# Graph network: attention layers, edge network and mean aggregation over 3125 nodes

A Trainium2 kernel in raw Bass, and a series of changes to it. Each change is traced through the code, then its result is given.

The kernel runs a graph network over 3125 nodes and 100000 edges, with the nodes in T = 25 tiles of P = 125 partitions. In each of the L0 = 4 attention layers, gathered edge rows arrive in `rows` in chunks of eight slots per receiver; Vector forms the scores with a running maximum, Scalar takes `Exp`, and Tensor sums the weighted rows in `acc_ps`. Beside this, Vector builds one-hot rows in `onehot` and Tensor adds them into `cnt_ps`; Scalar copies a finished tile to `cb`, Tensor transposes it into `ctT_ps`, and Scalar stores it through `ctT` into `cnt_d`. When the dense flag is 1, later passes gather rows of `cnt_d` into the ring `cring`. Every engine has its own queue, and semaphores counted per chunk, tile or pass order them, several of which Vector seeds before the layer loop.

## The inputs

The reference program's inputs, by name, type and shape:

~~~text
x: float32 [3125, 64]
src: int32 [100000]
dst: int32 [100000]
edge_attr_64: float32 [100000, 64]
L0_gnn_Ws: float32 [4, 64, 256]
L0_gnn_attn_l: float32 [4, 4, 64]
L0_gnn_attn_r: float32 [4, 4, 64]
L0_gnn_gat_bias: float32 [4, 256]
L0_gnn_h_bias: float32 [64]
L1_gnn_msg_W1: float32 [192, 128]
L1_gnn_msg_b1: float32 [128]
L1_gnn_msg_W2: float32 [128, 64]
L1_gnn_msg_b2: float32 [64]
L1_gnn_node_W1: float32 [128, 128]
L1_gnn_node_b1: float32 [128]
L1_gnn_node_W2: float32 [128, 64]
L1_gnn_node_b2: float32 [64]
L1_gnn_ln_scale: float32 [64]
L1_gnn_ln_offset: float32 [64]
L2_gnn_Wl: float32 [3, 64, 64]
L2_gnn_Wr: float32 [3, 64, 64]
L2_gnn_b: float32 [3, 64]
L2_gnn_gamma: float32 [3, 64]
L2_gnn_beta: float32 [3, 64]
L2_gnn_Wp: float32 [64, 192]
L2_gnn_bp: float32 [64]
L3_gnn_W: float32 [64, 64]
L3_gnn_b: float32 [64]
~~~

## The kernel

This version passes the check below. Parts that the changes do not touch are left out, as marked.

~~~python
from contextlib import ExitStack
import numpy as np
import concourse.bass as bass
from concourse import mybir
from concourse.alu_op_type import AluOpType as ALU
f32 = mybir.dt.float32
bf16 = mybir.dt.bfloat16
f16 = mybir.dt.float16
i32 = mybir.dt.int32
ACT = mybir.ActivationFunctionType
AX = mybir.AxisListType
N, E, D = 3125, 100000, 64
P = 125
T = N // P
GT = 5
NG = T // GT
ROWLEN = P
NROW = E // ROWLEN
HALF = NROW // 2
BLK = 4
NBLK = E // BLK
CH = 8
BPC = CH // BLK
HEADS = 4
L0, L2 = 4, 3
HID = 128
KEYCAP = 4095
KEYMUL = 4096
FAR = -1.0e30
MAXG = E // CH + (E // P) // CH + 3 * T + 2
AW = HEADS * (D + 1)
ROW0 = D + 1 + HEADS + 1
WIN = 784
WT, WP = 7, 112
BANK = 512
EXACT = 2048
RING = 5
PASSES = L2 + 1
def build(nc, x_in, src_in, dst_in, attr_in, W0, al0, ar0, gb0, hb0, mW1, mb1, mW2, mb2, nW1, nb1,
          nW2, nb2, lnS, lnO, Wl2, Wr2, b2_, gam2, bet2, Wp2, bp2, W3, b3, out):
    ctx = ExitStack()
    with ctx:
        def sb(name, shape, dt=f32):
            return ctx.enter_context(nc.sbuf_tensor(name, shape, dt))
        def pb(name, shape):
            return ctx.enter_context(nc.psum_tensor(name, shape, f32))
        def sem(name):
            return ctx.enter_context(nc.semaphore(name))
        def dram(name, shape, dt=f32):
            return nc.dram_tensor(name, shape, dt, kind="Internal").ap()
# ... lines 51 to 57 left out
        hist_d = dram("hist_d", [64 * 64, 1])
        cnt_d = dram("cnt_d", [L0 * WIN, N], f16)
        invd_d = dram("invd_d", [N])
        ident = sb("ident", [128, 128])
        ones = sb("ones", [1, 128])
        tail_end = sb("tail_end", [1, 1], i32)
        nodeid = sb("nodeid", [P, T])
        nodeid_i = sb("nodeid_i", [P, T], i32)
        iota8 = sb("iota8", [P, CH])
        iota8_i = sb("iota8_i", [P, CH], i32)
        iota64 = sb("iota64", [P, 64], f16)
        iota64_i = sb("iota64_i", [P, 64], i32)
        step3 = sb("step3", [P, 3])
        padrow = sb("padrow", [1, HID + 1 + HEADS + 1])
        ident16 = sb("ident16", [128, 128], f16)
        zeros16 = sb("zeros16", [P, BANK], f16)
        dense_i = sb("dense_i", [1, 1], i32)
        arena = sb("arena", [128, 23620])
        at = {"first": 0, "sums": 0}
        def share(part, parts, shape, dt=f32):
            words = int(np.prod(shape)) if dt in (f32, i32) else (int(np.prod(shape)) + 1) // 2
            lo = at[part]
            at[part] = lo + words
            assert at[part] <= 23620, (part, at[part])
            v = arena[0:parts, lo:lo + words]
            v = v if dt == f32 else v.bitcast(dt)[:, 0:int(np.prod(shape))]
            names = ["a", "b", "c"][:len(shape)]
            if len(shape) > 1:
                v = v.rearrange(f"p ({' '.join(names)}) -> p {' '.join(names)}", **dict(zip(names, shape)))
            return v
        firsts_i = share("first", 1, [NROW], i32)
        firsts = share("first", 1, [NROW])
        firsts_b = share("first", P, [NROW])
        wide = share("first", P, [T * HID])
        kcount = sb("kcount", [P, T])
        krow = sb("krow", [P, T])
        krow_i = sb("krow_i", [P, T], i32)
        start_i = sb("start_i", [P, T], i32)
        end_i = sb("end_i", [P, T], i32)
        pf = [sb(f"pf{i}", [P, T]) for i in range(6)]
        pi = [sb(f"pi{i}", [P, T], i32) for i in range(4)]
        keys_b = sb("keys_b", [P, N])
# ... lines 100 to 123 left out
        rstd = sb("rstd", [P, T])
        tab = sb("tab", [P, T, HID + 1])
        er = sb("er", [P, T, HEADS])
        tr5 = sb("tr5", [128, GT, P])
        idx = sb("idx", [P, 2, CH + BPC], i32)
        rows = sb("rows", [P, 2, CH, HID + 1])
        zz = sb("zz", [P, CH + 1, HEADS])
        pz = sb("pz", [P, CH + 1, HEADS])
        pe = sb("pe", [P, CH + 1, HEADS])
        mnew = sb("mnew", [P, HEADS])
        acc = sb("acc", [P, HEADS, D + 1])
        prod = share("first", P, [CH, HEADS, D + 1])
        rsave = sb("rsave", [P, HEADS])
        ids8 = sb("ids8", [P, CH])
        wofs = sb("wofs", [P, 1])
        iota_w_i = share("first", P, [WIN], i32)
        iota_w = share("first", P, [WIN], f16)
        onehot = share("first", P, [CH, WIN], f16)
# ... lines 142 to 164 left out
        OHC = NROW // T
# ... lines 166 to 202 left out
        WL = sb("WL", [D, L0 + 1, 2 * HEADS])
# ... lines 204 to 207 left out
        ps = pb("ps", [128, 8 * BANK])
        def bank(b, parts=128, n=1):
            return ps[0:parts, b * BANK:(b + n) * BANK]
        firsts_ps = bank(0, P, 2).rearrange("p (b c) -> p b c", b=2)[:, :, 0:HALF]
# ... lines 212 to 345 left out
        MAXC = MAXG - 1
        def wait_reg(eng, sem_, value):
            eng.wait_ge(sem_, value).then_inc(s_gate, 1)
        def is_dense(eng):
            return eng.value_load(dense_i[0:1, 0:1], min_val=0, max_val=1)
        def chunk_range(eng, t):
            lo = eng.value_load(cs_i[0:1, bass.ds(t, 1)], min_val=0, max_val=MAXC)
            hi = eng.value_load(cs_i[0:1, bass.ds(t + 1, 1)], min_val=1, max_val=MAXC)
            return lo, hi
        def chunk_count(eng):
            return eng.value_load(cs_i[0:1, T:T + 1], min_val=2, max_val=MAXC)
        block = ctx.enter_context(nc.Block())
        @block.sync
        def _(eng):
            with nc.allow_non_contiguous_dma("the receivers of every 125th edge, and node records"):
                eng.dma_start(firsts_i[:, :], dst_in.rearrange("(k m) -> m k", m=ROWLEN)[0:1, :])\
# ... lines 362 to 413 left out
                with eng.Fori(0, pairs) as n:
                    for b in range(2):
# ... lines 416 to 419 left out
                        eng.wait_ge(s_recst[b], (n + 1) * 16).then_inc(s_recfree, 1)
                def load_index(c, b):
                    eng.dma_start(idx[:, b, :], rec_d[bass.ds(c, 1)].rearrange("o p c -> (o p) c"))\
                       .then_inc(s_idx[b], 16)
                def relay_pass(k, landed, per_chunk):
                    with eng.Fori(0, pairs) as n:
                        following = eng.snap((n + 1) % pairs)
                        for b in range(2):
                            eng.wait_ge(landed[b], (k * pairs + n + 1) * 16 * per_chunk).then_inc(s_rows, 1)
                            load_index(following * 2 + b, b)
# ... lines 430 to 435 left out
                eng.dma_start(hist_d.rearrange("(a b) o -> a (b o)", b=64), hist[:, :]).then_inc(s_histst, 16)
                eng.wait_ge(s_invd, 1)
                eng.dma_start(invd_d.rearrange("(t p) -> p t", p=P), invd[:, :]).then_inc(s_invst, 16)
                eng.wait_ge(s_invst, 16)
# ... lines 440 to 450 left out
        def _(eng):
# ... lines 452 to 493 left out
            with eng.Fori(0, pairs) as n:
                for b in range(2):
                    wait_reg(eng, s_bix, n * 2 + b + 1)
                    for j in range(BPC):
                        eng.indirect_dma_start(out=raw_src[:, b, j * BLK:(j + 1) * BLK], out_offset=None, in_=src_blocks,
                                               in_offset=bass.IndirectOffsetOnAxis(ap=blk_ix[:, b, j:j + 1], axis=0))\
                           .then_inc(s_raw[b], 16)
            def scatter_table(table, width, k):
                for t in range(T):
                    eng.indirect_dma_start(out=table, out_offset=bass.IndirectOffsetOnAxis(ap=perm[:, t:t + 1], axis=0),
                                           in_=tab[:, t, 0:width], in_offset=None).then_inc(s_tabst, 16)
                wait_reg(eng, s_tabst, (k + 1) * 16 * T)
            attr_blocks = attr_in.rearrange("(k m) d -> k (m d)", m=BLK)
            def gather_pass(k, table, width, landed, edges=False):
                with eng.Fori(0, pairs) as n:
                    for b in range(2):
# ... lines 510 to 516 left out
                            eng.indirect_dma_start(out=attr[:, b, j * BLK:(j + 1) * BLK, :].rearrange("p s d -> p (s d)"),
                                                   out_offset=None, in_=attr_blocks,
                                                   in_offset=bass.IndirectOffsetOnAxis(ap=idx[:, b, CH + j:CH + j + 1], axis=0))\
                               .then_inc(landed[b], 16)
            eng.wait_ge(s_pad, 64)
            with eng.Fori(0, L0) as layer:
                wait_reg(eng, s_tabr, (layer + 1) * T)
                scatter_table(tab0_d, ROW0, layer)
                gather_pass(layer, tab0_d, ROW0, s_land)
            eng.wait_ge(s_tab1, 2)
            scatter_table(tab1_d, HID + 1, L0)
            gather_pass(L0, tab1_d, HID + 1, s_land1, edges=True)
            eng.wait_ge(s_histst, 16)
            for t in range(T):
                eng.indirect_dma_start(out=odeg[:, t:t + 1], out_offset=None, in_=hist_d,
                                       in_offset=bass.IndirectOffsetOnAxis(ap=perm[:, t:t + 1], axis=0)).then_inc(s_deg, 16)
            dense = is_dense(eng)
            with eng.If(dense == 1):
                eng.wait_ge(s_cntst, 16 * (L0 * T + 1))
                eng.wait_ge(s_invd, 1)
                with eng.Fori(0, PASSES) as layer:
                    for t in range(T):
                        b = t % RING
                        wait_reg(eng, s_ringf, layer * T + (t + 1))
                        eng.indirect_dma_start(out=cring[:, b, :], out_offset=None, in_=cnt_d,
                                               in_offset=bass.IndirectOffsetOnAxis(ap=perm[:, t:t + 1], axis=0))\
                           .then_inc(s_ring[b], 16)
            with eng.If(dense == 0):
                with eng.Fori(0, PASSES) as layer:
                    wait_reg(eng, s_tab2, layer + 1)
                    scatter_table(tab2_d, D, layer + (L0 + 1))
                    gather_pass(layer + (L0 + 1), tab2_d, D, s_land)
            eng.wait_ge(s_out, 1)
            for t in range(T):
                eng.indirect_dma_start(out=out, out_offset=bass.IndirectOffsetOnAxis(ap=perm[:, t:t + 1], axis=0),
                                       in_=x[:, t, :], in_offset=None).then_inc(s_outst, 16)
            eng.wait_ge(s_outst, 16 * T)
        @block.scalar
        def _(eng):
            def deviations(k):
                eng.wait_ge(s_var, k)
                eng.activation(std[:, :], stat[:, :], ACT.Sqrt).then_inc(s_std, 1)
            deviations(1)
            for g in range(NG):
                j = slice(g * GT, (g + 1) * GT)
                eng.wait_ge(s_itr, g + 1)
                eng.activation(tr5[0:D, :, :], tr_ps[0:D, :, 0:P], ACT.Copy).then_inc(s_itrs, 1)
                eng.wait_ge(s_imm, g + 1)
                eng.activation(tab[:, j, D + 1:D + 1 + HEADS], mm_ps[:, :, 0:HEADS], ACT.Copy)
                eng.activation(er[:, j, :], mm_ps[:, :, HEADS:2 * HEADS], ACT.Copy)
                eng.drain().then_inc(s_tabr, GT)
            eng.wait_ge(s_cs, 1)
            chunks = chunk_count(eng)
            with eng.Fori(0, L0) as layer:
                with eng.Fori(0, T) as t:
                    lo, hi = chunk_range(eng, t)
                    with eng.Fori(lo, hi) as c:
                        eng.wait_ge(s_z, layer * chunks + c + 1)
                        eng.activation(pe[:, :, :], pz[:, :, :], ACT.Exp).then_inc(s_p, 1)
                    done = layer * T + t + 1
                    eng.wait_ge(s_cnt, done)
                    eng.activation(cb.rearrange("p (b c) -> p b c", b=2), cnt_ps, ACT.Copy).then_inc(s_cb, 1)
                    eng.wait_ge(s_uTp, done)
                    eng.activation(uT[:, :, :], uT_ps, ACT.Copy).then_inc(s_uT, 1)
                    eng.wait_ge(s_hn, done)
                    eng.activation(hs[:, :], hn_ps, ACT.Copy).then_inc(s_hs, 1)
                    eng.activation(tab[:, bass.ds(t, 1), 0:D].rearrange("p o d -> p (o d)"), hn_ps, ACT.Copy)
                    eng.wait_ge(s_hTp, done)
                    eng.activation(hT[:, :], hT_ps, ACT.Copy).then_inc(s_hT, 1)
                    eng.wait_ge(s_elr, done)
                    eng.activation(tab[:, bass.ds(t, 1), D + 1:D + 1 + HEADS].rearrange("p o d -> p (o d)"),
                                   elr_ps[:, 0:HEADS], ACT.Copy)
                    eng.activation(er[:, bass.ds(t, 1), :].rearrange("p o d -> p (o d)"),
                                   elr_ps[:, HEADS:2 * HEADS], ACT.Copy)
                    eng.drain().then_inc(s_tabr, 1)
                    eng.wait_ge(s_cntst, done * 16)
                    eng.wait_ge(s_ctTp, done)
                    eng.activation(ctT, ctT_ps[:, :, 0:P], ACT.Copy).then_inc(s_ctT, 1)
                    eng.wait_ge(s_ctT, done)
                    eng.dma_start(cnt_d[bass.ds(layer * WIN, WIN), bass.ds(t * P, P)].rearrange("(k p) i -> p k i", p=WP),
                                  ctT).then_inc(s_cntst, 16)
            eng.wait_ge(s_wTp, 1)
            eng.activation(wT[:, :, :], wT_ps, ACT.Copy).then_inc(s_wT, 1)
            deviations(2)
            for g in range(NG):
                j = slice(g * GT, (g + 1) * GT)
                eng.wait_ge(s_tr, g + 1)
                eng.activation(tr5[0:D, :, :], tr_ps[0:D, :, 0:P], ACT.Copy).then_inc(s_trs, 1)
                eng.wait_ge(s_mm, g + 1)
                eng.activation(tab[:, j, 0:HID], mm_ps, ACT.Copy).then_inc(s_mms, 1)
            eng.drain().then_inc(s_tab1, 1)
            with eng.Fori(0, T) as t:
                lo, hi = chunk_range(eng, t)
                with eng.Fori(lo, hi) as c:
                    eng.wait_ge(s_rows, chunks * L0 + c + 1)
                    eng.activation(at_s[:, :, :], attr[:, bass.ds(c % 2, 1), :, :].rearrange("p o s d -> p (o s) d"),
                                   ACT.Copy).then_inc(s_at, 1)
                    eng.wait_ge(s_atTp, c + 1)
                    eng.activation(atT[:, :, :], atT_ps, ACT.Copy).then_inc(s_atT, 1)
                    for q in range(2):
                        eng.wait_ge(s_hidp, c * 2 + q + 1)
                        eng.activation(hidT[:, q, :, :], hid_ps[q], ACT.Relu).then_inc(s_hid, 1)
            eng.wait_ge(s_w1, 16 * 13)
            for g in range(NG):
                eng.wait_ge(s_tr, NG + g + 1)
                eng.activation(tr5[:, :, :], tr_ps[:, :, 0:P], ACT.Copy).then_inc(s_trs, 1)
                eng.wait_ge(s_mm, NG + g + 1)
                eng.activation(zT5[:, :, :], mmT_ps[:, :, 0:P], ACT.Relu, bias=nb1c[:, 0:1]).then_inc(s_mms, 1)
            deviations(3)
            deviations(4)
            eng.wait_ge(s_trall, 1)
            eng.activation(hTall, tiles_ps[0:D, :, 0:P], ACT.Copy).then_inc(s_hTc, 1)
            dense = is_dense(eng)
            def gathered_sums(k):
                with eng.If(dense == 0):
                    eng.wait_ge(s_aggtr, k)
                    eng.activation(aggT[0:D, :].rearrange("p (t n) -> p t n", n=P), tiles_ps[0:D, :, 0:P], ACT.Copy)\
                       .then_inc(s_aggT, 1)
            with eng.Fori(0, L2) as layer:
# ... lines 636 to 643 left out
                eng.wait_ge(s_back, layer + 1)
                eng.activation(tab[:, :, 0:D], tiles_ps[0:P, :, 0:D], ACT.Copy).then_inc(s_backc, 1)
            deviations(5)
            eng.wait_ge(s_trall, 2)
            eng.activation(hTall, tiles_ps[0:D, :, 0:P], ACT.Copy).then_inc(s_hTc, 1)
            deviations(6)
            gathered_sums(PASSES)
        @block.tensor
        def _(eng):
# ... lines 653 to 655 left out
                last = eng.matmul(firsts_ps[:, b, :], ones[0:1, 0:P], firsts[0:1, b * HALF:(b + 1) * HALF],
                                  start=True, stop=True)
            last.then_inc(s_firstp, 1)
            eng.wait_ge(s_WL, 1)
            eng.wait_ge(s_h, 1)
            for g in range(NG):
                if g:
                    eng.wait_ge(s_tabr, g * GT)
                for j in range(GT):
                    last = eng.transpose(tr_ps[0:D, j, 0:P], h[:, g * GT + j, :], ident[0:P, 0:P])
                last.then_inc(s_itr, 1)
                eng.wait_ge(s_itrs, g + 1)
                for j in range(GT):
                    last = eng.matmul(mm_ps[:, j, 0:2 * HEADS], tr5[0:D, j, :], WL[:, 0, :], start=True, stop=True)
                last.then_inc(s_imm, 1)
            eng.wait_ge(s_cs, 1)
            chunks = chunk_count(eng)
            eng.wait_ge(s_tabr, T)
            with eng.Fori(0, L0) as layer:
                with eng.Fori(0, T) as t:
                    done = layer * T + t + 1
                    lo, hi = chunk_range(eng, t)
                    wait_reg(eng, s_own, done)
                    own = tab[:, bass.ds(t, 1), 0:D + 1].to_broadcast([P, HEADS, D + 1])
                    eng.matmul(acc_ps, ident[0:P, 0:P], own, start=True, stop=True).then_inc(s_accp, 1)
                    wait_reg(eng, s_cb, done)
                    for b in range(2):
                        eng.matmul(cnt_ps[:, b, :], ident16[0:P, 0:P], zeros16[:, 0:WIN // 2], start=True, stop=False,
                                   skip_group_check=True)
                    with eng.Fori(lo, hi) as c:
                        wait_reg(eng, s_prod, layer * chunks + c + 1)
                        for k in range(CH):
                            last = eng.matmul(acc_ps, ident[0:P, 0:P], prod[:, k, :, :], start=(k == 0), stop=(k == CH - 1))
                        last.then_inc(s_accp, 1)
                        wait_reg(eng, s_ones, layer * chunks + c + 1)
                        for k in range(CH):
                            for b in range(2):
                                last = eng.matmul(cnt_ps[:, b, :], ident16[0:P, 0:P],
                                                  onehot[:, k, b * (WIN // 2):(b + 1) * (WIN // 2)],
                                                  start=False, stop=False, skip_group_check=True)
                        last.then_inc(s_cntu, 1)
                    for b in range(2):
                        last = eng.matmul(cnt_ps[:, b, :], ident16[0:P, 0:P], zeros16[:, 0:WIN // 2], start=False, stop=True,
                                          skip_group_check=True)
                    last.then_inc(s_cnt, 1)
                    wait_reg(eng, s_u, done)
                    for k in range(2):
                        last = eng.transpose(uT_ps[:, k, :], u[:, 2 * k:2 * k + 2, :].rearrange("p h d -> p (h d)"),
                                             ident[0:P, 0:P])
                    last.then_inc(s_uTp, 1)
                    eng.wait_ge(s_uT, done)
                    wl = W0s[:, bass.ds(layer, 1), :, :].rearrange("p o k d -> p (o k) d")
                    eng.matmul(hn_ps, uT[:, 0, :], wl[:, 0, :], start=True, stop=False)
                    eng.matmul(hn_ps, uT[:, 1, :], wl[:, 1, :], start=False, stop=False)
                    eng.matmul(hn_ps, ident[0:P, 0:P], gbs[:, bass.ds(layer, 1), :].rearrange("p o d -> p (o d)"),
                               start=False, stop=True).then_inc(s_hn, 1)
                    wait_reg(eng, s_hs, done)
                    eng.transpose(hT_ps, hs[:, :], ident[0:P, 0:P]).then_inc(s_hTp, 1)
                    eng.wait_ge(s_hT, done)
                    eng.matmul(elr_ps, hT[:, :], WL[:, bass.ds(layer + 1, 1), :].rearrange("p o d -> p (o d)"),
                               start=True, stop=True).then_inc(s_elr, 1)
                    wait_reg(eng, s_cb, done + 1)
                    for k in range(WT):
                        last = eng.transpose(ctT_ps[:, k, 0:P], cb[:, k * WP:(k + 1) * WP], ident16[0:P, 0:P])
                    last.then_inc(s_ctTp, 1)
            eng.wait_ge(s_w2, 16 * 9)
            eng.wait_ge(s_ctT, L0 * T)
            for k in range(10):
                last = eng.transpose(wT_ps[:, k, :], wnat[:, k, :], ident[0:D, 0:D])
            last.then_inc(s_wTp, 1)
            eng.wait_ge(s_w1, 16 * 13)
            eng.wait_ge(s_h, 2)
            for g in range(NG):
                if g == 0:
                    eng.wait_ge(s_wT, 1)
                for j in range(GT):
                    last = eng.transpose(tr_ps[0:D, j, 0:P], h[:, g * GT + j, :], ident[0:P, 0:P])
                last.then_inc(s_tr, 1)
                eng.wait_ge(s_trs, g + 1)
# ... lines 735 to 786 left out
            dense = is_dense(eng)
            def transpose_features(k):
                eng.wait_ge(s_h, 2 + k)
                for t in range(T):
                    last = eng.transpose(tiles_ps[0:D, t, 0:P], h[:, t, :], ident[0:P, 0:P])
                last.then_inc(s_trall, 1)
                eng.wait_ge(s_hTc, k)
            def sums(k):
                with eng.If(dense == 1):
                    wait_reg(eng, s_parts, k + 1)
# ... lines 797 to 845 left out
        def _(eng):
            V = nc.vector
# ... lines 848 to 940 left out
            with eng.Fori(0, T) as t:
                lo, hi = chunk_range(eng, t)
                V.tensor_copy(cur[:, :], edge_cur[:, bass.ds(t, 1), :].rearrange("p o c -> p (o c)"))
                with eng.Fori(lo, hi) as c:
# ... lines 945 to 955 left out
                    V.drain()
                    V.scalar_tensor_tensor(prod[:, 0, 0, 0:CH], raw, float(-N), vmask[:, 1, :], ALU.add, ALU.mult)
                    V.tensor_tensor(cur[:, :], cur[:, :], step3[:, :], ALU.add)
                    V.tensor_copy(rec[:, CH:CH + BPC], bix)
                    V.drain()
                    V.tensor_scalar(rec[:, 0:CH], prod[:, 0, 0, 0:CH], float(N), None, ALU.add)
                    V.drain().then_inc(s_recm, 1)
            eng.wait_ge(s_w0, 16 * (3 * L0 + 4))
            V.memset(WL[:, :, :], 0.0)
            V.drain()
            for k in range(2):
                for l in range(L0):
                    V.tensor_tensor(sq[0:D, 0:HEADS, :], W0k[:, l, :, :], alr[:, k, l, :, :], ALU.mult)
                    V.drain()
                    V.tensor_reduce(WL[:, l, k * HEADS:(k + 1) * HEADS], sq[0:D, 0:HEADS, :], AX.X, ALU.add)
                    V.drain()
            V.tensor_reduce(gbs[:, :, :], gbb[:, :, :, :].rearrange("p l h d -> p l d h"), AX.X, ALU.add)
            V.drain().then_inc(s_WL, 1)
            def normed(k, inp, outp, relu):
                V.tensor_reduce(stat[:, :], inp[:, :, :], AX.X, ALU.add)
                V.drain()
# ... lines 977 to 984 left out
                V.tensor_scalar(stat[:, :], stat[:, :], 1.0 / D, 1e-5, ALU.mult, ALU.add).then_inc(s_var, 1)
                eng.wait_ge(s_std, k)
                V.reciprocal(rstd[:, :], std[:, :])
                V.drain()
                V.tensor_tensor(sq[:, :, :], xc[:, :, :], rstd[:, :].unsqueeze(2).to_broadcast([P, T, D]), ALU.mult)
                V.drain()
                if relu:
                    V.tensor_scalar(outp[:, :, :], sq[:, :, :], 0.0, None, ALU.max)
                else:
                    V.tensor_copy(outp[:, :, :], sq[:, :, :])
                V.drain()
            eng.wait_ge(s_x, 16 * T)
            normed(1, x, h, True)
            V.tensor_copy(tab[:, :, 0:D], h[:, :, :])
            V.memset(tab[:, :, D:D + 1], 1.0)
            V.memset(wofs[:, :], 0.0)
            V.drain().then_inc(s_h, 1)
            V.sem_inc(s_free, 2)
            V.sem_inc(s_cb, 1)
            V.sem_inc(s_cntst, 16)
            with eng.Fori(0, L0) as layer:
                wait_reg(eng, s_tabr, (layer + 1) * T)
                with eng.Fori(0, T) as t:
                    lo, hi = chunk_range(eng, t)
                    own = tab[:, bass.ds(t, 1), :].rearrange("p o c -> p (o c)")
                    er_t = er[:, bass.ds(t, 1), :].rearrange("p o c -> p (o c)")
                    V.drain()
                    V.tensor_tensor(mnew[:, :], own[:, D + 1:D + 1 + HEADS], er_t, ALU.add)
                    V.memset(acc[:, :, :], 0.0)
                    V.memset(rsave[:, :], 0.0)
                    V.drain().then_inc(s_own, 1)
                    V.scalar_tensor_tensor(zz[:, CH, :], mnew[:, :], 0.2, mnew[:, :], ALU.mult, ALU.max)
                    V.drain()
                    with eng.Fori(lo, hi) as c:
                        eng.wait_ge(s_rows, layer * chunks + c + 1)
                        R = rows[:, bass.ds(c % 2, 1), :, :].rearrange("p o s c -> p (o s) c")
                        V.tensor_tensor(zz[:, 0:CH, :], R[:, :, D + 1:D + 1 + HEADS],
# ... lines 1022 to 1024 left out
                        V.drain()
                        V.tensor_reduce(mnew[:, :], zz[:, :, :].rearrange("p s h -> p h s"), AX.X, ALU.max)
                        V.drain()
                        V.tensor_tensor(pz[:, :, :], zz[:, :, :], mnew[:, :].unsqueeze(1).to_broadcast([P, CH + 1, HEADS]),
                                        ALU.subtract).then_inc(s_z, 1)
                        V.drain()
                        V.tensor_copy(zz[:, CH, :], mnew[:, :])
                        eng.wait_ge(s_p, layer * chunks + c + 1)
                        V.tensor_tensor(acc[:, :, :], acc[:, :, :],
                                        rsave[:, :].unsqueeze(2).to_broadcast([P, HEADS, D + 1]), ALU.mult)
                        V.drain()
                        eng.wait_ge(s_accp, c + (layer * chunks + layer * T + t + 1))
                        V.tensor_tensor(acc[:, :, :], acc[:, :, :], acc_ps, ALU.add)
                        V.tensor_copy(rsave[:, :], pe[:, CH, :])
                        V.tensor_tensor(prod, R[:, :, 0:D + 1].unsqueeze(2).to_broadcast([P, CH, HEADS, D + 1]),
                                        pe[:, 0:CH, :].unsqueeze(3).to_broadcast([P, CH, HEADS, D + 1]), ALU.mult)
                        V.tensor_scalar(ids8[:, :], R[:, :, ROW0 - 1], wofs[:, 0:1], None, ALU.add).then_inc(s_free, 1)
                        V.drain().then_inc(s_prod, 1)
                        eng.wait_ge(s_cntu, c + layer * chunks)
                        for k in range(CH):
                            last = V.tensor_scalar(onehot[:, k, :], iota_w, ids8[:, k:k + 1], None, ALU.is_equal)
                        last.then_inc(s_ones, 1)
                    V.drain()
                    V.tensor_tensor(acc[:, :, :], acc[:, :, :],
                                    rsave[:, :].unsqueeze(2).to_broadcast([P, HEADS, D + 1]), ALU.mult)
                    V.drain()
                    eng.wait_ge(s_accp, hi + (layer * chunks + layer * T + t + 1))
                    V.tensor_tensor(acc[:, :, :], acc[:, :, :], acc_ps, ALU.add)
                    V.drain()
                    V.reciprocal(rden[:, :], acc[:, :, D])
                    V.drain()
                    V.tensor_tensor(u[:, :, :], acc[:, :, 0:D], rden[:, :].unsqueeze(2).to_broadcast([P, HEADS, D]),
                                    ALU.mult).then_inc(s_u, 1)
                V.tensor_scalar(wofs[:, :], wofs[:, :], float(-WIN), None, ALU.add)
                V.drain()
            eng.wait_ge(s_tabr, (L0 + 1) * T)
            V.tensor_tensor(x[:, :, :], x[:, :, :], tab[:, :, 0:D], ALU.add)
            V.drain()
            V.tensor_tensor(x[:, :, :], x[:, :, :], hbb[:, :].unsqueeze(1).to_broadcast([P, T, D]), ALU.add)
            V.drain()
            normed(2, x, h, True)
            V.tensor_copy(cat[:, :, 0:D], h[:, :, :])
            V.memset(tab[:, :, HID:HID + 1], 1.0)
            V.drain().then_inc(s_h, 1)
            eng.wait_ge(s_w1, 16 * 13)
# ... lines 1070 to 1081 left out
            with eng.Fori(0, T) as t:
                lo, hi = chunk_range(eng, t)
                hl = hilo[:, :, bass.ds(t * OHC, OHC)]
                for k in range(2):
# ... lines 1086 to 1090 left out
                with eng.Fori(lo, hi) as c:
                    wait_reg(eng, s_rows, chunks * L0 + c + 1)
                    R = rows[:, bass.ds(c % 2, 1), :, :].rearrange("p o s c -> p (o s) c")
                    for q in range(2):
# ... lines 1095 to 1130 left out
            V.drain()
            eng.wait_ge(s_cntst, 16 * (L0 * T + 1))
            normed(4, x, h, True)
            V.tensor_copy(tab[:, :, 0:D], h[:, :, :])
            V.tensor_scalar(stat[:, :], deg[:, :], 1.0, None, ALU.max)
            V.drain().then_inc(s_h, 1)
            V.sem_inc(s_tab2, 1)
            V.reciprocal(invd[:, :], stat[:, :]).then_inc(s_invd, 1)
            V.tensor_copy(iw[:, 0:D], ident[0:D, 0:D])
            V.memset(hp3, 0.0)
            V.tensor_tensor(x[:, :, :], x[:, :, :], bpb[:, :].unsqueeze(1).to_broadcast([P, T, D]), ALU.add)
            V.drain()
            def sum_pass(k):
                with eng.Fori(0, T) as t:
                    lo, hi = chunk_range(eng, t)
                    V.memset(macc[:, :], 0.0)
                    with eng.Fori(lo, hi) as c:
                        eng.wait_ge(s_rows, chunks * k + c + 1)
                        R = rows[:, bass.ds(c % 2, 1), :, :].rearrange("p o s c -> p (o s) c")
                        V.tensor_reduce(msum[:, :], R[:, :, 0:D].rearrange("p s d -> p d s"), AX.X, ALU.add)\
# ... lines 1151 to 1157 left out
            V.sem_inc(s_ringf, RING)
            def sums(k, scaled):
                with eng.If(dense == 1):
                    V.tensor_copy(hp12[:, :, 0:D], tab[:, :, 0:D])
# ... lines 1162 to 1238 left out
_INS = ['x', 'src', 'dst', 'edge_attr_64', 'L0_gnn_Ws', 'L0_gnn_attn_l', 'L0_gnn_attn_r', 'L0_gnn_gat_bias',
# ... lines 1240 to 1242 left out
def kernel(**inputs):
# ... lines 1244 to 1247 left out
    for name in _INS:
        a = np.ascontiguousarray(inputs[name])
        arrays[f"in_{name}_dram"] = a
        args.append(nc.dram_tensor(f"in_{name}_dram", a.shape, mybir.dt.from_np(a.dtype), kind="ExternalInput").ap())
    args.append(nc.dram_tensor("out_0_dram", [N, D], f32, kind="ExternalOutput").ap())
# ... lines 1253 to 1256 left out
~~~

## The check

Each version is built for the chip and then run in the instruction-level simulator with its race detector on. The run must end, and the outputs must be finite and agree with the reference within bounds. A version can fail by a data race (a PSUM bank conflict among them), a semaphore race, a deadlock, NaN or inf, wrong values, a read of memory that it has not written, or a refusal by the build. The simulator fills memory that was never written with NaN and refuses most reads of bytes that still belong to an earlier tile.

## Change 1, to the kernel above

~~~diff
--- before.py
+++ after.py
@@ -532,8 +532,7 @@
                                        in_offset=bass.IndirectOffsetOnAxis(ap=perm[:, t:t + 1], axis=0)).then_inc(s_deg, 16)
             dense = is_dense(eng)
             with eng.If(dense == 1):
-                eng.wait_ge(s_cntst, 16 * (L0 * T + 1))
-                eng.wait_ge(s_invd, 1)
+                eng.wait_ge(s_cntst, 16 * L0 * T)
                 with eng.Fori(0, PASSES) as layer:
                     for t in range(T):
                         b = t % RING
~~~

In the branch for `dense == 1` on the GpSimd queue, the change lowers the wait on `s_cntst` from `16 * (L0 * T + 1)` to `16 * L0 * T` and removes the wait on `s_invd`. Two things are to be checked: whether every store into `cnt_d` has landed before the first gather into `cring`, and whether that gather remains ordered after all Vector work it depends on.

Vector seeds `s_cntst` with 16, and Scalar's loop adds 16 for each of L0 * T = 100 stores, 1616 in all. Each tile waits for `done * 16` before it refills `ctT`, so the stores land one at a time and 1600 stands for the seed and 99 stores. GpSimd's own wait leaves the last store open. The first gather also sits behind `wait_reg(eng, s_ringf, layer * T + (t + 1))`, which needs 1. Vector supplies that with `V.sem_inc(s_ringf, RING)`, further down its queue than its own `eng.wait_ge(s_cntst, 16 * (L0 * T + 1))`. That wait needs 1616, so all 100 stores have landed.

The gather reads `cnt_d` and `perm` and writes `cring`; it takes nothing from `invd`. Between Vector's wait and its release stand `V.reciprocal(invd[:, :], stat[:, :]).then_inc(s_invd, 1)`, the add of `bpb`, and a `V.drain()`. The PSUM page of the Trainium skill says that a drain waits for the engine to go fully idle. A gather admitted by `s_ringf` therefore follows the reciprocal and all Vector work before it, which is everything `s_invd` reported.

Verdict: it passes the check.

Result: the version passed the check.

## Change 2, to the kernel above

This one passes the check and is taken as given; a later change starts from it.

~~~diff
--- before.py
+++ after.py
@@ -565,15 +565,27 @@
                 eng.activation(tab[:, j, D + 1:D + 1 + HEADS], mm_ps[:, :, 0:HEADS], ACT.Copy)
                 eng.activation(er[:, j, :], mm_ps[:, :, HEADS:2 * HEADS], ACT.Copy)
                 eng.drain().then_inc(s_tabr, GT)
+            def store_counts(done, layer, t):
+                eng.wait_ge(s_cntst, done * 16)
+                eng.wait_ge(s_ctTp, done)
+                eng.activation(ctT, ctT_ps[:, :, 0:P], ACT.Copy).then_inc(s_ctT, 1)
+                eng.wait_ge(s_ctT, done)
+                eng.dma_start(cnt_d[bass.ds(layer * WIN, WIN), bass.ds(t * P, P)].rearrange("(k p) i -> p k i", p=WP),
+                              ctT).then_inc(s_cntst, 16)
             eng.wait_ge(s_cs, 1)
             chunks = chunk_count(eng)
             with eng.Fori(0, L0) as layer:
                 with eng.Fori(0, T) as t:
                     lo, hi = chunk_range(eng, t)
-                    with eng.Fori(lo, hi) as c:
+                    done = layer * T + t + 1
+                    eng.wait_ge(s_z, layer * chunks + lo + 1)
+                    eng.activation(pe[:, :, :], pz[:, :, :], ACT.Exp).then_inc(s_p, 1)
+                    with eng.If(done > 1):
+                        before = eng.snap((done + (L0 * T - 2)) % (L0 * T))
+                        store_counts(before + 1, before // T, before % T)
+                    with eng.Fori(lo + 1, hi) as c:
                         eng.wait_ge(s_z, layer * chunks + c + 1)
                         eng.activation(pe[:, :, :], pz[:, :, :], ACT.Exp).then_inc(s_p, 1)
-                    done = layer * T + t + 1
                     eng.wait_ge(s_cnt, done)
                     eng.activation(cb.rearrange("p (b c) -> p b c", b=2), cnt_ps, ACT.Copy).then_inc(s_cb, 1)
                     eng.wait_ge(s_uTp, done)
@@ -589,12 +601,7 @@
                     eng.activation(er[:, bass.ds(t, 1), :].rearrange("p o d -> p (o d)"),
                                    elr_ps[:, HEADS:2 * HEADS], ACT.Copy)
                     eng.drain().then_inc(s_tabr, 1)
-                    eng.wait_ge(s_cntst, done * 16)
-                    eng.wait_ge(s_ctTp, done)
-                    eng.activation(ctT, ctT_ps[:, :, 0:P], ACT.Copy).then_inc(s_ctT, 1)
-                    eng.wait_ge(s_ctT, done)
-                    eng.dma_start(cnt_d[bass.ds(layer * WIN, WIN), bass.ds(t * P, P)].rearrange("(k p) i -> p k i", p=WP),
-                                  ctT).then_inc(s_cntst, 16)
+            store_counts(L0 * T, L0 - 1, T - 1)
             eng.wait_ge(s_wTp, 1)
             eng.activation(wT[:, :, :], wT_ps, ACT.Copy).then_inc(s_wT, 1)
             deviations(2)
@@ -1000,6 +1007,7 @@
             V.memset(wofs[:, :], 0.0)
             V.drain().then_inc(s_h, 1)
             V.sem_inc(s_free, 2)
+            V.sem_inc(s_cntu, 1)
             V.sem_inc(s_cb, 1)
             V.sem_inc(s_cntst, 16)
             with eng.Fori(0, L0) as layer:
@@ -1040,7 +1048,7 @@
                                         pe[:, 0:CH, :].unsqueeze(3).to_broadcast([P, CH, HEADS, D + 1]), ALU.mult)
                         V.tensor_scalar(ids8[:, :], R[:, :, ROW0 - 1], wofs[:, 0:1], None, ALU.add).then_inc(s_free, 1)
                         V.drain().then_inc(s_prod, 1)
-                        eng.wait_ge(s_cntu, c + layer * chunks)
+                        eng.wait_ge(s_cntu, c + (layer * chunks + 1))
                         for k in range(CH):
                             last = V.tensor_scalar(onehot[:, k, :], iota_w, ids8[:, k:k + 1], None, ALU.is_equal)
                         last.then_inc(s_ones, 1)
~~~

## Change 3, to the kernel above

~~~diff
--- before.py
+++ after.py
@@ -1000,6 +1000,7 @@
             V.memset(wofs[:, :], 0.0)
             V.drain().then_inc(s_h, 1)
             V.sem_inc(s_free, 2)
+            V.sem_inc(s_cntu, 1)
             V.sem_inc(s_cb, 1)
             V.sem_inc(s_cntst, 16)
             with eng.Fori(0, L0) as layer:
~~~

The change adds one Vector increment of `s_cntu` ahead of the layer loop and leaves the wait on `s_cntu` as it was. Two things are to be checked: whether `onehot` is rewritten only after the previous chunk's matmuls into `cnt_ps` have read it, and whether the wait on `s_accp` covers those matmuls wherever the wait on `s_cntu` does not.

Tensor raises `s_cntu` by 1 on the last of a chunk's 16 one-hot matmuls, and Vector waits for `c + layer * chunks`, the number of earlier chunks, before it rewrites `onehot`. The added `V.sem_inc(s_cntu, 1)` puts the semaphore one ahead of the finished chunks. In layer 0, tile 0, chunk `c` = 1 waits for 1, and the seed alone supplies it while chunk 0's one-hot matmuls are outstanding.

`s_accp` rises once for a tile's `own` matmul and once per chunk, on the last of eight `prod` matmuls. At `c` = 1 Vector has waited for 1 + 0 + 0 + 0 + 1 = 2, the `own` matmul and chunk 0's `prod` sum. Matmuls complete in program order, so this reaches up to that sum; chunk 0's one-hot matmuls come directly after it. At the first chunk of a later tile the count includes that tile's `own` matmul, which follows the old one-hot work, but at a tile's second chunk nothing does. Vector's write of `onehot[:, 0, :]` is unordered against Tensor's first one-hot read of it, a data race that can corrupt the counts.

Verdict: it fails with a data race.

Result: the version failed with a data race.

~~~text
RaceCondition: Single-core race (core 0)
WRITE(arena) without proper synchronization with prior op READ(arena) which is PE instruction #64, but this WRITE is only synchronized with PE instructions through #63.
Prior Instruction I-1928 :  PE Matmult out=[dt.float32@ps_set+1024:[[4096, 125], [1, 392]]] in=[dt.float16@arena_set+17712:[[47240, 125], [1, 392]], dt.float16@ident16_set:[[128, 125], [1, 125]]] start_tensor_calc=False stop_tensor_calc=False tile_size=(128, 128) tile_position=(0, 0) 
[cut]
~~~

## Change 4, on top of change 2

~~~diff
--- before.py
+++ after.py
@@ -601,7 +601,12 @@
                     eng.activation(er[:, bass.ds(t, 1), :].rearrange("p o d -> p (o d)"),
                                    elr_ps[:, HEADS:2 * HEADS], ACT.Copy)
                     eng.drain().then_inc(s_tabr, 1)
-            store_counts(L0 * T, L0 - 1, T - 1)
+                    eng.wait_ge(s_cntst, done * 16)
+                    eng.wait_ge(s_ctTp, done)
+                    eng.activation(ctT, ctT_ps[:, :, 0:P], ACT.Copy).then_inc(s_ctT, 1)
+                    eng.wait_ge(s_ctT, done)
+                    eng.dma_start(cnt_d[bass.ds(layer * WIN, WIN), bass.ds(t * P, P)].rearrange("(k p) i -> p k i", p=WP),
+                                  ctT).then_inc(s_cntst, 16)
             eng.wait_ge(s_wTp, 1)
             eng.activation(wT[:, :, :], wT_ps, ACT.Copy).then_inc(s_wT, 1)
             deviations(2)
~~~

The change replaces the closing call of `store_counts` with the same steps written inline at the end of the loop body over `t`, and keeps the call under `done > 1`. Two things are to be checked: whether `s_cntst` and `s_ctT` rise once per tile, as their waits assume, and whether `ctT` is rewritten only after the DMA that reads it has landed.

The inline steps run at the end of all 100 tiles, and the call under `eng.If(done > 1)` runs 99 more times for the tile before. Tiles 1 to 99 are copied and stored twice, so `s_cntst` and `s_ctT` rise twice for each, while every wait counts one rise per tile.

At `done` = 1 the inline wait for 16 is met by Vector's seed. Scalar fills `ctT` and starts the DMA that reads it, which brings `s_cntst` to 32 when it lands. At `done` = 2, after the first `Exp`, `store_counts` runs for tile 1. It waits for `s_cntst` at 16, still the seed, and for `s_ctTp` at 1, already met. Its activation writes `ctT` with nothing placing it after the first DMA's read, which is a data race.

That copy brings the same counts, because `ctT_ps` is rewritten only after the next `cb` copy, so here the DMA would read the same values. The inline copy at `done` = 2 brings different counts, and its wait for 32 is met by the seed and one store while the repeated store can still be reading.

Verdict: it fails with a data race.

Result: the version failed with a data race.

~~~text
RaceCondition: Single-core race (core 0)
WRITE(arena) without proper synchronization with prior op READ(arena) that updates window_counts_stored to 32, but this WRITE only waited on window_counts_stored >= 0. The prior op is SDMA packets on HWDGE queue of Activation (qActDynamicHW) engines 0,1,2,3,4,5,6,7,8,9,10,11,12,13,14,15 (#0 on engine 0).
Prior Instruction I-1637 : ACT DMACopy out=[dt.float16@cnt_d_set:R[Activation_tmp_1635][[3125, 112], [350000, 7], [1, 125]], R64[Activation_bcreg1_lo:Activation_bcreg1_hi]] in=[dt.float16@arena_set+24768:[[47240, 112], [125, 7], [1, 125]], R64[Activation_bcreg1_lo:Activation_bcreg1_hi]] queue=qActDynamicHW mode=Copy oob_is_err=True cce_op=AluOpType.bypass single_packet=False ant_dge_precooked=True  update:S[window_counts_stored]+=16
[cut]
~~~
